# A change to a kernel

A Trainium2 kernel in raw Bass. Each change is traced through the code before it is run; then its result is given, and at the end why.

## The inputs

From the reference program:

~~~python
kernel_name = 'mk_gps_d1_gnn_r32_85af66'
~~~

The reference program's inputs, by name, type and shape:

~~~text
x: float32 [3125, 256]
src: int32 [50000]
dst: int32 [50000]
L0_gnn_W1: float32 [256, 128]
L0_gnn_b1: float32 [128]
L0_gnn_W2: float32 [128, 256]
L0_gnn_b2: float32 [256]
L0_mix_t: float32 [4]
L0_mix_w_qkv: float32 [256, 384]
L0_mix_mem_kv: float32 [2, 4, 32, 4]
L0_mix_w_out: float32 [128, 256]
L0_mix_b_out: float32 [256]
L0_mix_g_out: float32 [256]
L0_mix_g_pre: float32 [256]
L0_ffn_router_w: float32 [8, 256]
L0_ffn_w1: float32 [8, 256, 256]
L0_ffn_b1: float32 [8, 256]
L0_ffn_w2: float32 [8, 256, 256]
L0_ffn_b2: float32 [8, 256]
~~~

## The kernel

This version passes the check below. Parts that the changes do not touch are left out, as marked.

~~~python
from contextlib import ExitStack
import concourse.bass as bass
from concourse import mybir
ALU = mybir.AluOpType
ACT = mybir.ActivationFunctionType
AX = mybir.AxisListType
F32 = mybir.dt.float32
BF16 = mybir.dt.bfloat16
F16 = mybir.dt.float16
F32R = mybir.dt.float32r
I32 = mybir.dt.int32
P = 128
NODES, DIM, HID, EDGES = 3125, 256, 128, 50000
HEADS, HEAD_DIM, MEM = 4, 32, 4
EXPERTS = 8
W = 5
PT = 125
C = 5
SLOTS = C * W
WINDOWS = NODES // W
EDGE_TILES = -(-EDGES // P)
TCH = -(-EDGE_TILES // P)
TLAST = EDGE_TILES - (TCH - 1) * P
STEPS = 1024
CH = STEPS // P
KEYS = SLOTS * W
NO_NODE = 4000
NO_KEY = 1000.0
UNIT = 8
GROUP = 4
GROUPS = P // GROUP
QKV = 3 * HID
assert EDGE_TILES + WINDOWS - 1 <= STEPS and SLOTS * PT == NODES
class Steps:
    def __init__(self, eng, sem):
        self.eng, self.sem, self.n, self.base = eng, sem, 0, 0
    def did(self, ins):
        ins.then_inc(self.sem, 1)
        self.n += 1
    def wait(self):
        self.eng.wait_ge(self.sem, self.base + self.n)
    def enter(self, i, per):
        self.start, self.per, self.base = self.n, per, i * per
    def leave(self, count):
        assert self.n - self.start == self.per, (self.n - self.start, self.per)
        self.n, self.base = self.start + count * self.per, 0
def gps_layer(nc, x, src, dst, gnn_w1, gnn_b1, gnn_w2, gnn_b2, w_qkv, mem_kv, w_out, b_out, g_out,
              g_pre, router_w, moe_w1, moe_b1, moe_w2, moe_b2, out, dbg=None):
    ctx = ExitStack()
    with ctx:
        def sb(name, shape, dt, scope=ctx):
            return scope.enter_context(nc.sbuf_tensor(name, shape, dt))
        def sem(name):
            return ctx.enter_context(nc.semaphore(name))
        psA, psB, psC, psD = (ctx.enter_context(nc.psum_tensor(f"ps{n}", [P, 1024], F32)) for n in "ABCD")
        ident = sb("ident", [P, P], F32)
# ... lines 57 to 64 left out
        acc = sb("acc", [P, SLOTS, DIM], F32)
        hs = sb("hs", [P, SLOTS, HID], F32)
        dinv = sb("dinv", [P, SLOTS], F32)
        key = sb("key", [P, STEPS + P + 2 * UNIT], BF16)
        brow = sb("brow", [P, STEPS + P + 2 * UNIT], BF16)
        ones_row = sb("ones_row", [1, P], F32)
        hs_max = sb("hs_max", [P, 1], F32)
        top_hs = sb("top_hs", [1, 4], F32)
        scale = sb("scale", [P, 2], F32)
        sel = sb("sel", [P, CH, WINDOWS], F16)
        b1_all = sb("b1_all", [P, HID], F32)
        b2_all = sb("b2_all", [P, DIM], F32)
        w2g = sb("w2g", [P, DIM], F32)
        stats = sb("stats", [P, SLOTS, 6], F32)
        mv = sb("mv", [P, SLOTS, 2], F32)
        rstd = sb("rstd", [P, SLOTS], F32)
        small = sb("small", [P, 4, SLOTS], F32)
        wr = sb("wr", [P, 2, EXPERTS], F32)
        rw_nat = sb("rw_nat", [EXPERTS, DIM], F32)
        eb2 = sb("eb2", [EXPERTS, DIM], F32)
        eb1_nat = sb("eb1_nat", [2 * EXPERTS, P], F32)
        eb1 = sb("eb1", [P, 2 * EXPERTS], F32)
        comb = sb("comb", [P, SLOTS, EXPERTS], F32)
        with ExitStack() as st:
# ... lines 89 to 147 left out
                w_raw = sb("w_raw", [P, 2, EXPERTS, 2, DIM], F32, raw)
            w_lo = sb("w_lo", [P, 2, EXPERTS, 2, DIM], F32R, st)
            tok = sb("tok", [P, W, DIM], F32, st)
            tokT_hi = sb("tokT_hi", [P, 2, SLOTS * PT], F32R, st)
            tokT_lo = sb("tokT_lo", [P, 2, SLOTS * PT], F32R, st)
# ... lines 153 to 158 left out
            logit = sb("logit", [P, SLOTS, EXPERTS], F32, st)
# ... lines 160 to 163 left out
            combT = sb("combT", [EXPERTS, 2, 4 * PT], F32, st)
        pads = sem("pads")
        consts = sem("consts")
        in_edges = sem("in_edges")
        in_x = sem("in_x")
        in_w = sem("in_w")
        in_moe = sem("in_moe")
        v_ = sem("vector_steps")
        a_ = sem("scalar_steps")
        ident_ok = sem("ident_ok")
        q_ready = sem("q_ready")
        q_spread = sem("q_spread")
        q_used = sem("q_used")
# ... lines 177 to 213 left out
        tok_ok = sem("tok_ok")
        tok_added = sem("tok_added")
        tt_hi = sem("tt_hi")
        tt_lo = sem("tt_lo")
# ... lines 218 to 223 left out
        wr_ok = sem("wr_ok")
# ... lines 225 to 238 left out
        hs_ok = sem("hs_ok")
        hs_hi = sem("hs_hi")
        hs_lo = sem("hs_lo")
        max_ok = sem("max_ok")
        max_in = sem("max_in")
# ... lines 244 to 254 left out
        block = ctx.enter_context(nc.Block())
        TOKEN_PARTS = ((0, 0, W, psA[:, 0:W * P]), (1, 0, 3, psA[:, W * P:8 * P]), (1, 3, W, psC[:, 512:512 + 2 * P]))
# ... lines 257 to 259 left out
        def _(sp):
            full = (TCH - 1) * P
            n_last = EDGES // P - full
            tail = EDGES - (EDGES // P) * P
            sp.wait_ge(pads, 3)
            for e_sb, e in ((e_dst, dst), (e_src, src)):
                sp.dma_start(e_sb[:, 0:TCH - 1, :], e[0:full * P].rearrange("(c p e) -> p c e", p=P, e=P)).then_inc(in_edges, 16)
                sp.dma_start(e_sb[0:n_last, TCH - 1, :], e[full * P:(full + n_last) * P].rearrange("(p e) -> p e", e=P)).then_inc(in_edges, 16)
                sp.dma_start(e_sb[n_last:n_last + 1, TCH - 1, 0:tail], e[(full + n_last) * P:EDGES].rearrange("(p e) -> p e", p=1)).then_inc(in_edges, 16)
            ends = dst[0:(EDGES // P) * P].rearrange("(t e) -> t e", e=P)[:, P - 1:P]
            sp.dma_start(prev_dst[1:P, 0:1], ends[0:P - 1, :], allow_slow_non_contiguous=True).then_inc(in_edges, 16)
            for c in range(1, TCH):
                k = P if c < TCH - 1 else TLAST
                sp.dma_start(prev_dst[0:k, c:c + 1], ends[c * P - 1:c * P - 1 + k, :],
                             allow_slow_non_contiguous=True).then_inc(in_edges, 16)
            for lo, hi in ((0, 112), (112, PT)):
                sp.dma_start(acc_v[lo:hi], x_v[lo:hi]).then_inc(in_x, 16)
            loads = [
                (wcat[:, :, 0:HID], gnn_w1.rearrange("(k p) f -> p k f", p=P)),
# ... lines 279 to 291 left out
                (eb1_nat[:, :], moe_b1.rearrange("e (h p) -> (e h) p", p=P)),
            ]
            for to, frm in loads:
                sp.dma_start(to, frm).then_inc(in_w, 16)
            assert len(loads) == 15
            sp.wait_ge(summed, 2 * CH + 1)
            for i, w in enumerate((moe_w1, moe_w2)):
                sp.dma_start(w_raw[:, i, :, :, :].rearrange("p e k f -> p (e k) f"), w.rearrange("e (k p) f -> p (e k) f", p=P)).then_inc(in_moe, 16)
            out_v = out.rearrange("(c p m) f -> p c (m f)", p=PT, m=W)
            for c in range(C):
                group = min((W * c + W - 1) // 4, 6)
                sp.wait_ge(y_free, 2 + EXPERTS * (group + 1))
                for lo, hi in ((0, 112), (112, PT)):
                    sp.dma_start(out_v[lo:hi, c], acc_v[lo:hi, c]).then_inc(s_out, 16)
            sp.wait_ge(s_out, 32 * C)
            if dbg:
                for n, (wait, ap, to) in enumerate(dbg(locals_)):
                    if n == 0:
                        sp.wait_ge(*wait)
                    sp.dma_start(to, ap).then_inc(s_dbg, 16)
                sp.wait_ge(s_dbg, 16 * (n + 1))
        IN_W = 16 * 15
        IN_EDGES = 16 * 10
        @block.gpsimd
        def _(pool):
# ... lines 317 to 329 left out
            for i in range(2):
                pool.wait_ge(w_hi_ok, i + 1)
                pool.tensor_tensor(w_lo[:, i], w_raw[:, i], w_hi[:, i].bitcast(F32), ALU.subtract).then_inc(w_lo_ok, 1)
        CONSTS = 9
        @block.vector
        def _(v):
# ... lines 336 to 340 left out
            st.did(v.tensor_scalar(prev_w[:], prev_dst[:], 1.0 / W, -0.4, ALU.mult, ALU.add))
            v.tensor_scalar(ident[:], ident_row[:], ident_col[:], None, ALU.is_equal).then_inc(ident_ok, 1)
            st.wait()
            st.did(v.scalar_tensor_tensor(q_r[:], dst_w[:], -float(W), e_dst[:], ALU.mult, ALU.add))
# ... lines 345 to 358 left out
            st.wait()
            v.nop().then_inc(q_ready, 1)
            v.wait_ge(q_spread, 1)
            v.tensor_tensor(outside[:], psA[:], iota_s[:], ALU.not_equal).then_inc(q_used, 1)
# ... lines 363 to 397 left out
            for n in range(SLOTS):
                v.tensor_scalar(xn[0:PT, n, :], acc[0:PT, n, :], mv[0:PT, n, 0:1], rstd[0:PT, n:n + 1],
                                ALU.subtract, ALU.mult).then_inc(xn_ok, 1)
            v.wait_ge(in_w, IN_W)
            for k in range(2):
# ... lines 403 to 413 left out
            v.wait_ge(proj_q, SLOTS)
            v.tensor_reduce(kmax[0:PT, :], qkv[0:PT, :, HID:2 * HID].rearrange("p n f -> p f n"), AX.X, ALU.max).then_inc(mixdve, 1)
            v.tensor_reduce(kmax_col[:, 1:2], mem_k[:], AX.X, ALU.max).then_inc(mixdve, 1)
            v.wait_ge(mixpe, 1)
            st.did(v.tensor_reduce(kmax_col[:, 0:1], psA[:, 0:PT], AX.X, ALU.max))
# ... lines 419 to 421 left out
            st.wait()
            v.tensor_scalar(kmax_mat[:], ident[:], 0.0, kmax_col[:, 0:1], ALU.mult, ALU.add).then_inc(mixdve, 1)
            qv = qkv[0:PT, :, 0:HID].rearrange("p n (h d) -> p n h d", h=HEADS)
            qr = qred[0:PT, :].rearrange("p (n h) -> p n h", h=HEADS)
            qr_b = qr.unsqueeze(3).to_broadcast([PT, SLOTS, HEADS, HEAD_DIM])
            st.did(v.tensor_reduce(qr, qv, AX.X, ALU.max))
            st.wait()
            v.tensor_tensor(qv, qv, qr_b, ALU.subtract).then_inc(qs_ok, 1)
            v.wait_ge(mixpe, 2)
            kv_ = qkv[0:PT, :, HID:2 * HID]
            v.tensor_tensor(kv_, kv_, psA[0:PT, 256:256 + HID].unsqueeze(1).to_broadcast([PT, SLOTS, HID]),
                            ALU.subtract).then_inc(mixdve, 1)
            v.tensor_copy(memvT[:, 0:P], psB[0:MEM, 256:256 + P]).then_inc(mixdve, 1)
            st.did(v.tensor_copy(memkT[:], psB[0:MEM, 0:P]))
            st.wait()
            v.tensor_tensor(memkT[:], memkT[:], psA[0:MEM, 256:256 + HID], ALU.subtract).then_inc(mixdve, 1)
            v.memset(memvT[:, P:P + 1], 1.0).then_inc(mixdve, 1)
            v.memset(ctx_m[:], 0.0).then_inc(mixdve, 1)
# ... lines 440 to 452 left out
            for h in range(HEADS):
                s = slice(h * HEAD_DIM, (h + 1) * HEAD_DIM)
                v.tensor_scalar(ctx_m[s, s], ctx_sb[s, s], zinv[s, :], HEAD_DIM ** -0.5, ALU.mult, ALU.mult).then_inc(mixdve, 1)
            v.wait_ge(mixpe, 4)
            v.tensor_copy(ctxT[:], psB[:, 0:P]).then_inc(mixdve, 1)
            v.wait_ge(wr_in, 1)
            v.tensor_copy(wr[:], psD[:, 0:2 * EXPERTS].rearrange("p (k e) -> p k e", k=2)).then_inc(wr_ok, 1)
            v.tensor_copy(eb1[:], psD[:, 128:128 + 2 * EXPERTS]).then_inc(wr_ok, 1)
            v.wait_ge(mixpe, 5)
            v.tensor_copy(wmix[:], psB[:, 256:256 + DIM]).then_inc(mixdve, 1)
            for n in range(SLOTS):
                v.wait_ge(mo_in, n + 1)
                v.tensor_tensor(mix[0:PT, n, :], psC[0:PT, 512 * (n % 2):512 * (n % 2) + DIM], bout_all[0:PT, :], ALU.add).then_inc(mo_ok, 1)
            v.wait_ge(mss_ok, 1)
            st.did(v.tensor_scalar(small[0:PT, 3, :], small[0:PT, 3, :], 1e-12, 1.0 / DIM ** 0.5, ALU.max, ALU.mult))
# ... lines 468 to 475 left out
            st.wait()
            v.tensor_tensor(acc[0:PT], acc[0:PT], b2_all[0:PT, :].unsqueeze(1).to_broadcast([PT, SLOTS, DIM]), ALU.add).then_inc(mixdone, 1)
            def hot_unit(slot, column):
                cols = bass.ds(column, UNIT)
                for hot, n, val in ((hot_b, P, brow), (hot_k, KEYS, key)):
                    v.tensor_tensor(hot[:, slot], iota_j[:, 0:n, :].unsqueeze(1).to_broadcast([P, 2, n, GROUP]),
                                    val[:, cols].rearrange("p (g s) -> p g s", g=2).unsqueeze(2).to_broadcast([P, 2, n, GROUP]),
                                    ALU.is_equal).then_inc(hot_ready, 1)
            def make_scale(layer):
                st.did(v.tensor_reduce(hs_max[0:PT, :], hs[0:PT].rearrange("p n f -> p (n f)"), AX.X, ALU.max,
                                       apply_absolute_value=True))
                st.wait()
                v.nop().then_inc(max_ok, 1)
                v.wait_ge(max_in, layer + 1)
                st.did(v.tensor_reduce(top_hs[:, 0:1], psD[0:1, 768:768 + PT], AX.X, ALU.max))
                st.wait()
                st.did(v.tensor_scalar(top_hs[:, 0:1], top_hs[:, 0:1], 2.0 ** -90, None, ALU.max))
                st.wait()
                bits = top_hs[:, :].bitcast(I32)
                st.did(v.tensor_scalar(bits[:, 1:2], bits[:, 0:1], 0xFF << 23, None, ALU.bitwise_and))
                st.wait()
                st.did(v.tensor_scalar(bits[:, 2:3], bits[:, 1:2], -1.0, float((2 * 127 + 14) << 23), ALU.mult, ALU.add))
                st.did(v.tensor_scalar(bits[:, 3:4], bits[:, 1:2], float((14 - 7) << 23), None, ALU.subtract))
                st.wait()
                v.nop().then_inc(pow_ok, 1)
                v.wait_ge(pow_in, layer + 1)
                st.did(v.tensor_copy(scale[:, :], psD[:, 896:898]))
                st.wait()
                v.nop().then_inc(scale_ok, 1)
            def hs_low(c, n):
                v.wait_ge(hs_hi, n + 1)
                v.scalar_tensor_tensor(hs2[0:PT, bass.ds(W * c, W), 1, :], hs[0:PT, bass.ds(W * c, W), :], scale[0:PT, 0:1],
                                       hs2[0:PT, bass.ds(W * c, W), 0, :], ALU.mult, ALU.subtract).then_inc(hs_lo, 1)
            v.nop().then_inc(sums_free, 2)
            v.nop().then_inc(merge_used, 1)
            v.nop().then_inc(hs_ok, 1)
            v.nop().then_inc(g2_ok, 2)
            v.wait_ge(mixdone, 1)
            v.wait_ge(proj_h, SLOTS)
            st.wait()
            def hot_units(count, chunk, first, g):
                with v.Fori(0, count) as i:
                    for u in range(2):
                        v.wait_ge(built, 4 * i + 2 * (first + u + 1) + g)
                        hot_unit(u, 2 * UNIT * i + P * chunk + UNIT * (first + u))
            hot_units(9, 0, 0, 0)
            make_scale(0)
            with v.Fori(0, C) as c:
                hs_low(c, c)
            for layer in range(2):
                k0, g0 = CH * layer, GROUPS * (1 + CH * layer)
                def two_chunks(kp, last):
                    for par in range(2):
                        if not (last and par):
                            hot_units(7 if last else 8, 2 * kp + par + 1, 2, 2 * GROUPS * kp + (g0 + GROUPS * par))
                        v.wait_ge(hi_ok, 2 * kp + (k0 + par + 1))
                        hi_p, lo_p = (part2[:, part, bass.ds(2 * kp + par, 1), :].rearrange("p a f -> p (a f)") for part in range(2))
                        v.scalar_tensor_tensor(lo_p, (psB, psC)[par][:, 0:W * HID], 1.0 / P, hi_p, ALU.mult, ALU.subtract).then_inc(sums_free, 1)
                with v.Fori(0, CH // 2 - layer) as kp:
                    two_chunks(kp, False)
                if layer:
                    two_chunks(CH // 2 - 1, True)
                def post_of(c):
                    dv = dinv[0:PT, bass.ds(W * c, W)].unsqueeze(2).to_broadcast([PT, W, HID])
                    v.wait_ge(merged, c + (C * layer + 1))
                    v.scalar_tensor_tensor(post_v, psD[0:PT, 0:W * HID].rearrange("p (d f) -> p d f", d=W), scale[0:PT, 1:2],
                                           hs[0:PT, bass.ds(W * c, W), :], ALU.mult, ALU.add).then_inc(merge_used, 1)
                    v.wait_ge(merge_used, c + (C * layer + 2))
                    return dv
                post_v = post[0:PT, :].rearrange("p (d f) -> p d f", d=W)
                if layer == 0:
                    with v.Fori(0, C) as c:
                        st.enter(c, 2)
                        v.wait_ge(hs_ok, c + 1)
                        dv = post_of(c)
                        st.did(v.tensor_tensor(post_v, post_v, dv, ALU.mult))
                        st.wait()
                        st.did(v.tensor_tensor(post_v, post_v, b1_all[0:PT, :].unsqueeze(1).to_broadcast([PT, W, HID]), ALU.add))
                        st.wait()
                        v.scalar_tensor_tensor(hs[0:PT, bass.ds(W * c, W), :], post_v, 0.0, dv, ALU.max, ALU.mult).then_inc(hs_ok, 1)
                        st.leave(C)
                    v.wait_ge(hs_ok, C + 1)
                    make_scale(1)
                    with v.Fori(0, C) as c:
                        hs_low(c, c + C)
            def token_low(c):
                v.wait_ge(tt_hi, 3 * c + 3)
                for k, d0, d1, ps in TOKEN_PARTS:
                    cols = bass.ds(W * PT * c + PT * d0, PT * (d1 - d0))
                    v.tensor_tensor(tokT_lo[:, k, cols].rearrange("p (d q) -> p d q", q=PT), ps.rearrange("p (d q) -> p d q", q=P)[:, :, 0:PT],
                                    tokT_hi[:, k, cols].bitcast(F32).rearrange("p (d q) -> p d q", q=PT), ALU.subtract).then_inc(tt_lo, 1)
            def block(c, before):
                if before is not None:
                    v.wait_ge(at_in, c + 1)
                    v.wait_ge(tok_ok, c)
                dv = post_of(c)
                v.tensor_tensor(post_v, post_v, dv, ALU.mult).then_inc(post_ok, 1)
                a = acc[0:PT, bass.ds(W * c, W), :]
                if before is not None:
                    b = acc[0:PT, bass.ds(W * before, W), :]
                    v.tensor_tensor(b, b, tok[0:PT], ALU.add).then_inc(tok_added, 1)
                v.wait_ge(g2_in, c + 2)
                v.tensor_tensor(a[:, 0:4, :], psB[0:PT, :].rearrange("p (d f) -> p d f", d=4), a[:, 0:4, :], ALU.add).then_inc(g2_ok, 1)
                v.tensor_tensor(a[:, 4:5, :], psC[0:PT, 0:DIM].rearrange("p (d f) -> p d f", d=1), a[:, 4:5, :], ALU.add).then_inc(g2_ok, 1)
                v.wait_ge(g2_ok, 2 * c + 4)
                for d in range(W):
                    st.did(v.bn_stats(stats[0:PT, d, :], a[:, d, :]))
                st.wait()
                for d in range(W):
                    st.did(v.bn_aggr(mv[0:PT, d, :], stats[0:PT, d, :]))
                st.wait()
                v.tensor_scalar(small[0:PT, 2, 0:W], mv[0:PT, 0:W, 1], 1e-5, None, ALU.add).then_inc(var_ok, 1)
                if before is not None:
                    token_low(before)
                v.wait_ge(std_ok, c + 2)
                st.did(v.reciprocal(rstd[0:PT, 0:W], small[0:PT, 3, 0:W]))
                st.wait()
                if before is not None:
                    v.wait_ge(tok_added, c)
                for d in range(W):
                    ins = v.tensor_scalar(tok[0:PT, d, :], a[:, d, :], mv[0:PT, d, 0:1], rstd[0:PT, d:d + 1], ALU.subtract, ALU.mult)
                    if d < W - 1:
                        st.did(ins)
                ins.then_inc(tok_ok, 1)
            layer = 1
            v.nop().then_inc(tt_lo, 6)
            block(0, None)
            with v.Fori(0, C - 1) as i:
                st.enter(i, 3 * W)
                block(i + 1, i)
                st.leave(C - 1)
            v.wait_ge(tok_ok, C)
            st.did(v.tensor_tensor(acc[0:PT, W * (C - 1):SLOTS, :], acc[0:PT, W * (C - 1):SLOTS, :], tok[0:PT], ALU.add))
            token_low(C - 1)
            v.wait_ge(logit_in, 1)
            st.did(v.tensor_copy(logit[0:PT], psD[0:PT, 512:512 + SLOTS * EXPERTS].rearrange("p (n e) -> p n e", e=EXPERTS)))
            st.wait()
            for n in range(SLOTS):
                st.did(v.max(top[0:PT, n, :], logit[0:PT, n, :]))
            st.wait()
            for n in range(SLOTS):
                st.did(v.max_index(topi[0:PT, n, :], top[0:PT, n, :], logit[0:PT, n, :]))
            v.tensor_tensor(prob[0:PT], logit[0:PT], top[0:PT, :, 0:1].to_broadcast([PT, SLOTS, EXPERTS]), ALU.subtract).then_inc(lg_ok, 1)
            st.wait()
            for j in range(2):
# ... lines 621 to 640 left out
            def add_bias2(g, n0, tiles):
                v.wait_ge(eb_in, g + 1)
                a = acc[0:PT, bass.ds(n0, tiles), :]
                v.tensor_tensor(a, a, (psC, psD)[g % 2][0:PT, 0:DIM * tiles].rearrange("p (t f) -> p t f", f=DIM), ALU.add).then_inc(eb_ok, 1)
            st.wait()
            for g in range(7):
                add_bias2(g, 4 * g, 4 if g < 6 else 1)
            v.wait_ge(eb_ok, 7)
            def take(base, n0, tiles, f):
                v.wait_ge(down, base + (f + 3))
                v.wait_ge(y_free, base + (f + 2))
                for t in range(tiles):
                    a = acc[0:PT, bass.ds(n0 + t, 1), :].rearrange("p a f -> p (a f)")
                    cw = comb[0:PT, bass.ds(n0 + t, 1), f:f + 1].rearrange("p a e -> p (a e)")
                    y = v.scalar_tensor_tensor(a, (psC, psD)[f % 2][0:PT, DIM * t:DIM * t + DIM], cw, a, ALU.mult, ALU.add)
                y.then_inc(y_free, 1)
            def expert_group(base, n0, tiles, size):
                for e in range(EXPERTS + 1):
                    if e < EXPERTS:
                        v.wait_ge(down, base + (e + 1))
                        for h in range(2):
                            v.wait_ge(h_hi_ok, 2 * base + (2 * e + h + 1))
                            v.tensor_tensor(h_lo[:, e % 2, h, 0:size], g_sb[:, e % 2, h, 0:size], h_hi[:, e % 2, h, 0:size].bitcast(F32),
                                            ALU.subtract).then_inc(h_lo_ok, 1)
                    if e:
                        take(base, n0, tiles, e - 1)
            v.nop().then_inc(y_free, 2)
            v.nop().then_inc(h_lo_ok, 4)
            with v.Fori(0, 6) as g:
                expert_group(EXPERTS * g, 4 * g, 4, 4 * PT)
            expert_group(6 * EXPERTS, 24, 1, PT + 1)
        @block.tensor
        def _(pe):
# ... lines 674 to 701 left out
            def transposes(n):
                pe.wait_ge(xn_ok, n + 1)
                if n >= 2:
                    pe.wait_ge(xt_ok, n - 1)
                for k in range(2):
                    m = pe.transpose(psB[:, 512 * (n % 2) + P * k:512 * (n % 2) + P * k + PT], xn[0:PT, n, P * k:P * k + P], ident[0:PT, 0:PT])
                m.then_inc(xt_in, 1)
            def project(n):
                if n == 0:
                    pe.wait_ge(wcat_ok, 2)
                pe.wait_ge(xt_ok, n + 1)
                if n >= 2:
                    pe.wait_ge(proj_h, n - 1)
                    pe.wait_ge(proj_q, n - 1)
                for k in range(2):
                    m = pe.matmul(psC[0:PT, 512 * (n % 2):512 * (n % 2) + 512], xnT[:, n % 2, k, :], wcat[:, k, :], start=(k == 0), stop=(k == 1))
                m.then_inc(proj, 1)
# ... lines 719 to 736 left out
            pe.wait_ge(mixdve, 13)
            pe.transpose(psB[:, 0:P], ctx_m[:], ident[:, :]).then_inc(mixpe, 1)
            pe.wait_ge(mixdve, 14)
            pe.matmul(psB[:, 256:256 + DIM], ctxT[:], wout[:], start=True, stop=True).then_inc(mixpe, 1)
            pe.wait_ge(qs_ok, 2)
            def q_transpose(n):
                if n >= 2:
                    pe.wait_ge(qt_ok, n - 1)
                pe.transpose(psD[:, 512 * (n % 2):512 * (n % 2) + PT], qkv[0:PT, n, 0:HID], ident[0:PT, 0:PT]).then_inc(qt_in, 1)
            for k in range(2):
                pe.transpose(psD[:, EXPERTS * k:EXPERTS * k + EXPERTS], rw_nat[:, P * k:P * k + P], ident[0:EXPERTS, 0:EXPERTS])
            pe.transpose(psD[:, 128:128 + 2 * EXPERTS], eb1_nat[:], ident[0:2 * EXPERTS, 0:2 * EXPERTS]).then_inc(wr_in, 1)
            pe.wait_ge(mixpe, 5)
            pe.wait_ge(mixdve, 15)
            pe.wait_ge(wr_ok, 2)
            q_transpose(0)
            for n in range(SLOTS):
# ... lines 754 to 756 left out
                if n >= 2:
                    pe.wait_ge(mo_ok, n - 1)
                pe.matmul(psC[0:PT, 512 * (n % 2):512 * (n % 2) + DIM], qT[:, n % 2, :], wmix[:], start=True, stop=True).then_inc(mo_in, 1)
            def build(g, j, slot):
                if j % 2 == 0:
                    pe.wait_ge(hot_ready, g + 2)
                bank = 512 * (j % 2)
                for q in range(GROUP):
                    m = pe.matmul(psA[:, bank + KEYS * q:bank + KEYS * q + KEYS], hot_b[:, slot, j % 2, :, q], hot_k[:, slot, j % 2, :, q],
                                  start=True, stop=True)
                m.then_inc(built, 1)
            def add_slot(par, a, start):
                ca = counts5[0:PT, par, a, :, :]
                ha = hs2[0:PT, a, :, :]
                for d in range(W):
                    for part in range(2):
                        m = pe.matmul((psB, psC)[par][:, HID * d:HID * d + HID], ca[:, d, :], ha[:, part, :],
                                      start=start and part == 0 and d % 4 == 0, stop=part == 1, skip_group_check=True)
                return m
            def merge(c, used):
                pe.wait_ge(merge_used, used)
                for lo, hi in ((0, 512), (512, W * HID)):
                    for k in range(CH):
                        for part in range(2):
                            m = pe.matmul(psD[0:PT, lo:hi], sel[:, k, bass.ds(PT * c, PT)], part2[:, part, k, lo:hi],
                                          start=(k == 0 and part == 0), stop=(k == CH - 1 and part == 1))
                m.then_inc(merged, 1)
            pe.nop().then_inc(built, 4)
            pe.nop().then_inc(down, 2)
            pe.wait_ge(consts, 9)
            pe.nop().then_inc(at_in, 1)
            pe.nop().then_inc(g2_in, 1)
            pe.nop().then_inc(summed, 1)
            pe.wait_ge(mo_ok, SLOTS)
            with pe.Fori(0, 8) as i:
                for j in range(4):
                    pe.wait_ge(counts_ok, 4 * i + j + 1)
                    build(4 * i + j, j, j // 2)
            for layer in range(2):
                k0, g0 = CH * layer, GROUPS * (1 + CH * layer)
                pe.wait_ge(max_ok, layer + 1)
                pe.transpose(psD[0:1, 768:768 + PT], hs_max[0:PT, :], ident[0:PT, 0:PT]).then_inc(max_in, 1)
                pe.wait_ge(pow_ok, layer + 1)
                pe.matmul(psD[:, 896:898], ones_row[:, :], top_hs[:, 2:4], start=True, stop=True).then_inc(pow_in, 1)
                pe.wait_ge(hs_lo, C * (layer + 1))
                def two_chunks(kp, last):
                    for par in range(2):
                        pe.wait_ge(counts_ok, 2 * GROUPS * kp + (g0 + GROUPS * par + 2))
                        pe.wait_ge(sums_free, 2 * kp + (k0 + par + 1))
                        add_slot(par, 0, True)
                        due = 1
                        for j in range(0 if last and par else GROUPS):
                            g = 2 * GROUPS * kp + (g0 + GROUPS * par + j)
                            pe.wait_ge(counts_ok, g + 1)
                            build(g, j, j // 2 % 2)
                            while GROUPS * due < (SLOTS - 2) * (j + 1):
                                add_slot(par, due, False)
                                due += 1
                        for a in range(due, SLOTS):
                            m = add_slot(par, a, False)
                        m.then_inc(summed, 1)
                with pe.Fori(0, CH // 2 - layer) as kp:
                    two_chunks(kp, False)
# ... lines 820 to 822 left out
                if layer == 0:
                    with pe.Fori(0, C) as c:
                        merge(c, c + 1)
            def post_transposes(c):
                pe.wait_ge(post_ok, c + 1)
                pe.wait_ge(tt_lo, 3 * c + 3)
                for d in range(W):
                    m = pe.transpose(psA[:, P * d:P * d + PT], post[0:PT, HID * d:HID * d + HID], ident[0:PT, 0:PT])
                m.then_inc(at_in, 1)
            def times_w2(c):
                pe.wait_ge(at_ok, c + 1)
                pe.wait_ge(g2_ok, 2 * c + 2)
                for d in range(W):
                    o = psB[0:PT, DIM * d:DIM * d + DIM] if d < 4 else psC[0:PT, 0:DIM]
                    m = pe.matmul(o, aggT[:, d, 0:PT], w2g[:], start=True, stop=True)
                m.then_inc(g2_in, 1)
            def token_transposes(c):
                pe.wait_ge(tok_ok, c + 1)
                pe.wait_ge(tt_lo, 3 * c + 6)
                for j in range(2 * W):
                    o = psA[:, P * j:P * j + PT] if j < 8 else psC[:, 512 + P * (j - 8):512 + P * (j - 8) + PT]
                    m = pe.transpose(o, tok[0:PT, j % W, P * (j // W):P * (j // W) + P], ident[0:PT, 0:PT])
                m.then_inc(tt_in, 1)
            def logits(c):
                pe.wait_ge(tt_lo, 3 * c + 9)
                for n in range(W * c, W * c + W):
                    for k in range(2):
                        for part in range(2):
                            m = pe.matmul(psD[0:PT, 512 + EXPERTS * n:512 + EXPERTS * n + EXPERTS],
                                          (tokT_hi, tokT_lo)[part][:, k, PT * n:PT * n + PT].bitcast(F32), wr[:, k, :],
                                          start=(k == 0 and part == 0), stop=(k == 1 and part == 1))
                return m
            merge(0, C + 1)
            merge(1, C + 2)
            post_transposes(0)
            times_w2(0)
            with pe.Fori(0, C - 2) as i:
                merge(i + 2, i + (C + 3))
                post_transposes(i + 1)
                times_w2(i + 1)
                token_transposes(i)
            post_transposes(C - 1)
            times_w2(C - 1)
            token_transposes(C - 2)
            for c in range(C - 1):
                logits(c)
            token_transposes(C - 1)
            logits(C - 1).then_inc(logit_in, 1)
            def comb_transposes(g, tiles):
                if g == 0:
                    pe.wait_ge(comb_ok, 1)
                if g >= 2:
                    pe.wait_ge(ct_ok, g - 1)
                for t in range(tiles):
                    m = pe.transpose(psA[0:EXPERTS, 512 * (g % 2) + PT * t:512 * (g % 2) + PT * t + PT], comb[0:PT, 4 * g + t, :], ident[0:PT, 0:PT])
                m.then_inc(ct_in, 1)
            def bias2(g, tiles):
                pe.wait_ge(ct_ok, g + 1)
                if g >= 2:
                    pe.wait_ge(eb_ok, g - 1)
                for t in range(tiles):
                    m = pe.matmul((psC, psD)[g % 2][0:PT, DIM * t:DIM * t + DIM], combT[:, g % 2, PT * t:PT * t + PT], eb2[:], start=True, stop=True)
                m.then_inc(eb_in, 1)
            comb_transposes(0, 4)
            for g in range(7):
                if g < 6:
                    comb_transposes(g + 1, 4 if g < 5 else 1)
                bias2(g, 4 if g < 6 else 1)
            THREE = ((0, 0), (0, 1), (1, 0))
            def up(E, cols, size, e):
                pe.wait_ge(g_ok, 2 * E + 2)
                for h in range(2):
                    for i, (a, b) in enumerate(THREE):
                        for k in range(2):
                            m = pe.matmul((psA, psB)[e % 2][:, 512 * h:512 * h + size], (w_hi, w_lo)[a][:, 0, e, k, P * h:P * h + P],
                                          (tokT_hi, tokT_lo)[b][:, k, bass.ds(cols, size)], start=(i == 0 and k == 0), stop=(i == 2 and k == 1))
                    m.then_inc(upped, 1)
# ... lines 900 to 920 left out
        def _(act):
# ... lines 922 to 949 left out
            for n in range(SLOTS):
                act.wait_ge(qt_in, n + 1)
                if n >= 2:
                    act.wait_ge(mo_in, n - 1)
                act.copy(qT[:, n % 2, :], psD[:, 512 * (n % 2):512 * (n % 2) + PT]).then_inc(qt_ok, 1)
                if n >= 1:
                    act.wait_ge(mo_ok, n)
# ... lines 957 to 963 left out
            act.activation(small[0:PT, 3, :], small[0:PT, 2, :], ACT.Sqrt).then_inc(mss_ok, 1)
            act.nop().then_inc(counts_ok, 2)
            act.nop().then_inc(g_ok, 4)
            act.preload_act_table(ACT.Copy)
            def take_counts(g, par, j, col):
                act.wait_ge(built, g + 5)
                act.copy(counts[:, par, :, bass.ds(col, GROUP)].rearrange("p j s -> p s j"),
                         psA[:, 512 * (j % 2):512 * (j % 2) + GROUP * KEYS].rearrange("p (s j) -> p s j", s=GROUP)).then_inc(counts_ok, 1)
            def hs_high(layer):
                act.wait_ge(scale_ok, layer + 1)
                with act.Fori(0, C) as c:
                    act.activation(hs2[0:PT, bass.ds(W * c, W), 0, :], hs[0:PT, bass.ds(W * c, W), :], ACT.Copy, scale=scale[0:PT, 0:1]).then_inc(hs_hi, 1)
            with act.Fori(0, 8) as i:
                for j in range(4):
                    take_counts(4 * i + j, 0, j, 4 * GROUP * i + GROUP * j)
            hs_high(0)
            for layer in range(2):
# ... lines 981 to 983 left out
                def two_chunks(kp, last):
                    for par in range(2):
                        if not (last and par):
                            act.wait_ge(summed, 2 * kp + (k0 + par + 1))
                            with act.Fori(0, 8) as i:
                                for j in range(4):
                                    take_counts(2 * GROUPS * kp + 4 * i + (g0 + GROUPS * par + j), 1 - par, j, 4 * GROUP * i + GROUP * j)
                        act.wait_ge(summed, 2 * kp + (k0 + par + 2))
                        act.activation(part2[:, 0, bass.ds(2 * kp + par, 1), :].rearrange("p a f -> p (a f)"), (psB, psC)[par][:, 0:W * HID],
                                       ACT.Copy, scale=1.0 / P).then_inc(hi_ok, 1)
# ... lines 994 to 997 left out
                if layer == 0:
                    hs_high(1)
            def agg_copy(c):
                act.wait_ge(at_in, c + 2)
                act.wait_ge(g2_in, c + 1)
                act.copy(aggT[:, :, 0:PT], psA[:, 0:W * P].rearrange("p (d q) -> p d q", d=W)[:, :, 0:PT]).then_inc(at_ok, 1)
            def std(c):
                act.wait_ge(var_ok, c + 2)
                act.activation(small[0:PT, 3, 0:W], small[0:PT, 2, 0:W], ACT.Sqrt).then_inc(std_ok, 1)
            def token_high(c):
                act.wait_ge(tt_in, c + 1)
                for k, d0, d1, ps in TOKEN_PARTS:
                    act.copy(tokT_hi[:, k, bass.ds(W * PT * c + PT * d0, PT * (d1 - d0))].rearrange("p (d q) -> p d q", q=PT),
                             ps.rearrange("p (d q) -> p d q", q=P)[:, :, 0:PT]).then_inc(tt_hi, 1)
            def weights_high(i):
                act.wait_ge(in_moe, 32)
                act.copy(w_hi[:, i], w_raw[:, i]).then_inc(w_hi_ok, 1)
            agg_copy(0)
            std(0)
            weights_high(0)
            with act.Fori(0, C - 1) as i:
                agg_copy(i + 1)
                token_high(i)
                std(i + 1)
            token_high(C - 1)
            weights_high(1)
            act.wait_ge(lg_ok, 1)
            act.activation(prob[0:PT], prob[0:PT], ACT.Exp).then_inc(ex_ok, 1)
            for g in range(7):
                size = PT * (4 if g < 6 else 1)
# ... lines 1028 to 1031 left out
            act.preload_act_table(ACT.Gelu)
            act.wait_ge(wr_ok, 2)
            def hidden(base, size):
                for e in range(EXPERTS):
                    act.wait_ge(down, base + (e + 1))
                    for h in range(2):
                        E = 2 * base + (2 * e + h + 1)
                        act.wait_ge(upped, E)
                        act.wait_ge(h_lo_ok, E)
                        act.activation(g_sb[:, e % 2, h, 0:size], (psA, psB)[e % 2][:, 512 * h:512 * h + size], ACT.Gelu,
                                       bias=eb1[:, 2 * e + h:2 * e + h + 1]).then_inc(g_ok, 1)
                    for h in range(2):
                        act.wait_ge(g_ok, 2 * base + (2 * e + h + 5))
                        act.copy(h_hi[:, e % 2, h, 0:size], g_sb[:, e % 2, h, 0:size]).then_inc(h_hi_ok, 1)
# ... lines 1046 to 1048 left out
_INS = ['x', 'src', 'dst', 'L0_gnn_W1', 'L0_gnn_b1', 'L0_gnn_W2', 'L0_gnn_b2', 'L0_mix_w_qkv', 'L0_mix_mem_kv', 'L0_mix_w_out',
        'L0_mix_b_out', 'L0_mix_g_out', 'L0_mix_g_pre', 'L0_ffn_router_w', 'L0_ffn_w1', 'L0_ffn_b1', 'L0_ffn_w2', 'L0_ffn_b2']
_OUTS = [((NODES, DIM), 'float32')]
def kernel(**inputs):
# ... lines 1053 to 1058 left out
    for name in _INS:
        a = _np.ascontiguousarray(inputs[name])
        arrays[f"in_{name}_dram"] = a
        args.append(nc.dram_tensor(f"in_{name}_dram", a.shape, _mybir.dt.from_np(a.dtype), kind="ExternalInput").ap())
    for i, (shape, dtype) in enumerate(_OUTS):
        dt = _mybir.dt.from_np(_np.dtype(dtype))
        args.append(nc.dram_tensor(f"out_{i}_dram", shape, dt, kind="ExternalOutput").ap())
# ... lines 1066 to 1070 left out
~~~

## The check

Each version is built for the chip and then run in the instruction-level simulator with its race detector on. The run must end, and the outputs must be finite and agree with the reference within bounds. A version can fail by a data race, a semaphore race, a deadlock, NaN or inf, wrong values, a read of memory that it has not written, or a refusal by the build. The simulator fills memory that was never written with NaN and refuses most reads of bytes that still belong to an earlier tile.

## Change 1, to the kernel above

~~~diff
--- before.py
+++ after.py
@@ -68,7 +68,7 @@
         key = sb("key", [P, STEPS + P + 2 * UNIT], BF16)
         brow = sb("brow", [P, STEPS + P + 2 * UNIT], BF16)
         ones_row = sb("ones_row", [1, P], F32)
-        hs_max = sb("hs_max", [P, 1], F32)
+        hs_max = sb("hs_max", [P, C + 1], F32)
         top_hs = sb("top_hs", [1, 4], F32)
         scale = sb("scale", [P, 2], F32)
         sel = sb("sel", [P, CH, WINDOWS], F16)
@@ -79,7 +79,8 @@
         mv = sb("mv", [P, SLOTS, 2], F32)
         rstd = sb("rstd", [P, SLOTS], F32)
         small = sb("small", [P, 4, SLOTS], F32)
-        wr = sb("wr", [P, 2, EXPERTS], F32)
+        wr_hi = sb("wr_hi", [P, 2, EXPERTS], F32R)
+        wr_lo = sb("wr_lo", [P, 2, EXPERTS], F32R)
         rw_nat = sb("rw_nat", [EXPERTS, DIM], F32)
         eb2 = sb("eb2", [EXPERTS, DIM], F32)
         eb1_nat = sb("eb1_nat", [2 * EXPERTS, P], F32)
@@ -167,7 +168,7 @@
         in_edges = sem("in_edges")
         in_x = sem("in_x")
         in_w = sem("in_w")
-        in_moe = sem("in_moe")
+        in_w1, in_w2 = sem("in_w1"), sem("in_w2")
         v_ = sem("vector_steps")
         a_ = sem("scalar_steps")
         ident_ok = sem("ident_ok")
@@ -295,8 +296,8 @@
                 sp.dma_start(to, frm).then_inc(in_w, 16)
             assert len(loads) == 15
             sp.wait_ge(summed, 2 * CH + 1)
-            for i, w in enumerate((moe_w1, moe_w2)):
-                sp.dma_start(w_raw[:, i, :, :, :].rearrange("p e k f -> p (e k) f"), w.rearrange("e (k p) f -> p (e k) f", p=P)).then_inc(in_moe, 16)
+            for i, w, loaded in ((0, moe_w1, in_w1), (1, moe_w2, in_w2)):
+                sp.dma_start(w_raw[:, i, :, :, :].rearrange("p e k f -> p (e k) f"), w.rearrange("e (k p) f -> p (e k) f", p=P)).then_inc(loaded, 16)
             out_v = out.rearrange("(c p m) f -> p c (m f)", p=PT, m=W)
             for c in range(C):
                 group = min((W * c + W - 1) // 4, 6)
@@ -456,7 +457,10 @@
             v.wait_ge(mixpe, 4)
             v.tensor_copy(ctxT[:], psB[:, 0:P]).then_inc(mixdve, 1)
             v.wait_ge(wr_in, 1)
-            v.tensor_copy(wr[:], psD[:, 0:2 * EXPERTS].rearrange("p (k e) -> p k e", k=2)).then_inc(wr_ok, 1)
+            wr_ps = psD[:, 0:2 * EXPERTS].rearrange("p (k e) -> p k e", k=2)
+            st.did(v.tensor_copy(wr_hi[:], wr_ps))
+            st.wait()
+            v.tensor_tensor(wr_lo[:], wr_ps, wr_hi[:].bitcast(F32), ALU.subtract).then_inc(wr_ok, 1)
             v.tensor_copy(eb1[:], psD[:, 128:128 + 2 * EXPERTS]).then_inc(wr_ok, 1)
             v.wait_ge(mixpe, 5)
             v.tensor_copy(wmix[:], psB[:, 256:256 + DIM]).then_inc(mixdve, 1)
@@ -482,8 +486,7 @@
                                     val[:, cols].rearrange("p (g s) -> p g s", g=2).unsqueeze(2).to_broadcast([P, 2, n, GROUP]),
                                     ALU.is_equal).then_inc(hot_ready, 1)
             def make_scale(layer):
-                st.did(v.tensor_reduce(hs_max[0:PT, :], hs[0:PT].rearrange("p n f -> p (n f)"), AX.X, ALU.max,
-                                       apply_absolute_value=True))
+                st.did(v.tensor_reduce(hs_max[0:PT, 0:1], hs_max[0:PT, 1:C + 1], AX.X, ALU.max))
                 st.wait()
                 v.nop().then_inc(max_ok, 1)
                 v.wait_ge(max_in, layer + 1)
@@ -519,6 +522,9 @@
                         v.wait_ge(built, 4 * i + 2 * (first + u + 1) + g)
                         hot_unit(u, 2 * UNIT * i + P * chunk + UNIT * (first + u))
             hot_units(9, 0, 0, 0)
+            st.did(v.tensor_reduce(hs_max[0:PT, 1:C + 1], hs[0:PT].rearrange("p (c d) f -> p c (d f)", d=W), AX.X, ALU.max,
+                                   apply_absolute_value=True))
+            st.wait()
             make_scale(0)
             with v.Fori(0, C) as c:
                 hs_low(c, c)
@@ -545,7 +551,7 @@
                 post_v = post[0:PT, :].rearrange("p (d f) -> p d f", d=W)
                 if layer == 0:
                     with v.Fori(0, C) as c:
-                        st.enter(c, 2)
+                        st.enter(c, 3)
                         v.wait_ge(hs_ok, c + 1)
                         dv = post_of(c)
                         st.did(v.tensor_tensor(post_v, post_v, dv, ALU.mult))
@@ -553,8 +559,11 @@
                         st.did(v.tensor_tensor(post_v, post_v, b1_all[0:PT, :].unsqueeze(1).to_broadcast([PT, W, HID]), ALU.add))
                         st.wait()
                         v.scalar_tensor_tensor(hs[0:PT, bass.ds(W * c, W), :], post_v, 0.0, dv, ALU.max, ALU.mult).then_inc(hs_ok, 1)
+                        v.wait_ge(hs_ok, c + 2)
+                        st.did(v.tensor_reduce(hs_max[0:PT, bass.ds(c + 1, 1)], hs[0:PT, bass.ds(W * c, W), :].rearrange("p d f -> p (d f)"),
+                                               AX.X, ALU.max))
                         st.leave(C)
-                    v.wait_ge(hs_ok, C + 1)
+                    st.wait()
                     make_scale(1)
                     with v.Fori(0, C) as c:
                         hs_low(c, c + C)
@@ -564,16 +573,16 @@
                     cols = bass.ds(W * PT * c + PT * d0, PT * (d1 - d0))
                     v.tensor_tensor(tokT_lo[:, k, cols].rearrange("p (d q) -> p d q", q=PT), ps.rearrange("p (d q) -> p d q", q=P)[:, :, 0:PT],
                                     tokT_hi[:, k, cols].bitcast(F32).rearrange("p (d q) -> p d q", q=PT), ALU.subtract).then_inc(tt_lo, 1)
-            def block(c, before):
-                if before is not None:
+            def post2(c):
+                if c:
                     v.wait_ge(at_in, c + 1)
-                    v.wait_ge(tok_ok, c)
                 dv = post_of(c)
                 v.tensor_tensor(post_v, post_v, dv, ALU.mult).then_inc(post_ok, 1)
-                a = acc[0:PT, bass.ds(W * c, W), :]
-                if before is not None:
-                    b = acc[0:PT, bass.ds(W * before, W), :]
-                    v.tensor_tensor(b, b, tok[0:PT], ALU.add).then_inc(tok_added, 1)
+            layer = 1
+            v.nop().then_inc(tt_lo, 6)
+            post2(0)
+            for c in range(C):
+                a = acc[0:PT, W * c:W * c + W, :]
                 v.wait_ge(g2_in, c + 2)
                 v.tensor_tensor(a[:, 0:4, :], psB[0:PT, :].rearrange("p (d f) -> p d f", d=4), a[:, 0:4, :], ALU.add).then_inc(g2_ok, 1)
                 v.tensor_tensor(a[:, 4:5, :], psC[0:PT, 0:DIM].rearrange("p (d f) -> p d f", d=1), a[:, 4:5, :], ALU.add).then_inc(g2_ok, 1)
@@ -585,30 +594,28 @@
                     st.did(v.bn_aggr(mv[0:PT, d, :], stats[0:PT, d, :]))
                 st.wait()
                 v.tensor_scalar(small[0:PT, 2, 0:W], mv[0:PT, 0:W, 1], 1e-5, None, ALU.add).then_inc(var_ok, 1)
-                if before is not None:
-                    token_low(before)
+                if c < C - 1:
+                    post2(c + 1)
+                if c:
+                    v.wait_ge(tok_ok, c)
+                    b = acc[0:PT, W * (c - 1):W * c, :]
+                    v.tensor_tensor(b, b, tok[0:PT], ALU.add).then_inc(tok_added, 1)
+                    token_low(c - 1)
                 v.wait_ge(std_ok, c + 2)
                 st.did(v.reciprocal(rstd[0:PT, 0:W], small[0:PT, 3, 0:W]))
                 st.wait()
-                if before is not None:
+                if c:
                     v.wait_ge(tok_added, c)
                 for d in range(W):
                     ins = v.tensor_scalar(tok[0:PT, d, :], a[:, d, :], mv[0:PT, d, 0:1], rstd[0:PT, d:d + 1], ALU.subtract, ALU.mult)
                     if d < W - 1:
                         st.did(ins)
                 ins.then_inc(tok_ok, 1)
-            layer = 1
-            v.nop().then_inc(tt_lo, 6)
-            block(0, None)
-            with v.Fori(0, C - 1) as i:
-                st.enter(i, 3 * W)
-                block(i + 1, i)
-                st.leave(C - 1)
             v.wait_ge(tok_ok, C)
             st.did(v.tensor_tensor(acc[0:PT, W * (C - 1):SLOTS, :], acc[0:PT, W * (C - 1):SLOTS, :], tok[0:PT], ALU.add))
             token_low(C - 1)
             v.wait_ge(logit_in, 1)
-            st.did(v.tensor_copy(logit[0:PT], psD[0:PT, 512:512 + SLOTS * EXPERTS].rearrange("p (n e) -> p n e", e=EXPERTS)))
+            st.did(v.tensor_copy(logit[0:PT], psC[0:PT, 768:768 + SLOTS * EXPERTS].rearrange("p (n e) -> p n e", e=EXPERTS)))
             st.wait()
             for n in range(SLOTS):
                 st.did(v.max(top[0:PT, n, :], logit[0:PT, n, :]))
@@ -795,14 +802,14 @@
             for layer in range(2):
                 k0, g0 = CH * layer, GROUPS * (1 + CH * layer)
                 pe.wait_ge(max_ok, layer + 1)
-                pe.transpose(psD[0:1, 768:768 + PT], hs_max[0:PT, :], ident[0:PT, 0:PT]).then_inc(max_in, 1)
+                pe.transpose(psD[0:1, 768:768 + PT], hs_max[0:PT, 0:1], ident[0:PT, 0:PT]).then_inc(max_in, 1)
                 pe.wait_ge(pow_ok, layer + 1)
                 pe.matmul(psD[:, 896:898], ones_row[:, :], top_hs[:, 2:4], start=True, stop=True).then_inc(pow_in, 1)
-                pe.wait_ge(hs_lo, C * (layer + 1))
                 def two_chunks(kp, last):
                     for par in range(2):
                         pe.wait_ge(counts_ok, 2 * GROUPS * kp + (g0 + GROUPS * par + 2))
                         pe.wait_ge(sums_free, 2 * kp + (k0 + par + 1))
+                        pe.wait_ge(hs_lo, C * layer + 1)
                         add_slot(par, 0, True)
                         due = 1
                         for j in range(0 if last and par else GROUPS):
@@ -810,6 +817,8 @@
                             pe.wait_ge(counts_ok, g + 1)
                             build(g, j, j // 2 % 2)
                             while GROUPS * due < (SLOTS - 2) * (j + 1):
+                                if due % W == 0:
+                                    pe.wait_ge(hs_lo, C * layer + due // W + 1)
                                 add_slot(par, due, False)
                                 due += 1
                         for a in range(due, SLOTS):
@@ -843,29 +852,27 @@
                     o = psA[:, P * j:P * j + PT] if j < 8 else psC[:, 512 + P * (j - 8):512 + P * (j - 8) + PT]
                     m = pe.transpose(o, tok[0:PT, j % W, P * (j // W):P * (j // W) + P], ident[0:PT, 0:PT])
                 m.then_inc(tt_in, 1)
+            THREE = ((0, 0), (0, 1), (1, 0))
             def logits(c):
                 pe.wait_ge(tt_lo, 3 * c + 9)
-                for n in range(W * c, W * c + W):
-                    for k in range(2):
-                        for part in range(2):
-                            m = pe.matmul(psD[0:PT, 512 + EXPERTS * n:512 + EXPERTS * n + EXPERTS],
-                                          (tokT_hi, tokT_lo)[part][:, k, PT * n:PT * n + PT].bitcast(F32), wr[:, k, :],
-                                          start=(k == 0 and part == 0), stop=(k == 1 and part == 1))
+                for d in range(W):
+                    out_cols = psC[0:PT, bass.ds(768 + EXPERTS * W * c + EXPERTS * d, EXPERTS)]
+                    for i, (a, b) in enumerate(THREE):
+                        for k in range(2):
+                            m = pe.matmul(out_cols, (tokT_hi, tokT_lo)[a][:, k, W * PT * c + PT * d:W * PT * c + PT * d + PT],
+                                          (wr_hi, wr_lo)[b][:, k, :], start=(i == 0 and k == 0), stop=(i == 2 and k == 1))
                 return m
             merge(0, C + 1)
-            merge(1, C + 2)
-            post_transposes(0)
-            times_w2(0)
-            with pe.Fori(0, C - 2) as i:
-                merge(i + 2, i + (C + 3))
-                post_transposes(i + 1)
-                times_w2(i + 1)
-                token_transposes(i)
-            post_transposes(C - 1)
-            times_w2(C - 1)
-            token_transposes(C - 2)
-            for c in range(C - 1):
-                logits(c)
+            for c in range(C):
+                post_transposes(c)
+                times_w2(c)
+                if c < C - 1:
+                    merge(c + 1, C + c + 2)
+                if c >= 2:
+                    logits(c - 2)
+                if c >= 1:
+                    token_transposes(c - 1)
+            logits(C - 2)
             token_transposes(C - 1)
             logits(C - 1).then_inc(logit_in, 1)
             def comb_transposes(g, tiles):
@@ -888,7 +895,6 @@
                 if g < 6:
                     comb_transposes(g + 1, 4 if g < 5 else 1)
                 bias2(g, 4 if g < 6 else 1)
-            THREE = ((0, 0), (0, 1), (1, 0))
             def up(E, cols, size, e):
                 pe.wait_ge(g_ok, 2 * E + 2)
                 for h in range(2):
@@ -1010,15 +1016,15 @@
                     act.copy(tokT_hi[:, k, bass.ds(W * PT * c + PT * d0, PT * (d1 - d0))].rearrange("p (d q) -> p d q", q=PT),
                              ps.rearrange("p (d q) -> p d q", q=P)[:, :, 0:PT]).then_inc(tt_hi, 1)
             def weights_high(i):
-                act.wait_ge(in_moe, 32)
+                act.wait_ge((in_w1, in_w2)[i], 16)
                 act.copy(w_hi[:, i], w_raw[:, i]).then_inc(w_hi_ok, 1)
-            agg_copy(0)
-            std(0)
-            weights_high(0)
-            with act.Fori(0, C - 1) as i:
-                agg_copy(i + 1)
-                token_high(i)
-                std(i + 1)
+            for c in range(C):
+                agg_copy(c)
+                std(c)
+                if c == 1:
+                    weights_high(0)
+                if c:
+                    token_high(c - 1)
             token_high(C - 1)
             weights_high(1)
             act.wait_ge(lg_ok, 1)
~~~

### Trace

1. The diff, in order.
- `hs_max` grows to [P, 6]; `wr` becomes `wr_hi`/`wr_lo` in F32R; `in_moe` splits into `in_w1`/`in_w2`, on SP and ACT.
- `wr_lo` is formed by a vector subtract from psD and `wr_hi`.
- `make_scale` reduces `hs_max` columns 1 to 5; the columns are filled before layer 0, and in the layer-0 loop with 3 steps per trip.
- `block` becomes `post2` plus an unrolled loop; logits move from psD 512 to psC 768.
- PE's `hs_lo` wait moves inside `two_chunks`; logits use three F32R products; PE and ACT loops are unrolled and reordered.

2. Size. `hs_max` adds 20 bytes and the wr pair 64 bytes per partition. The total cannot be formed; growth is small.

3. `wr`. `st.did(v.tensor_copy(wr_hi[:], wr_ps))`, then `st.wait()`, then the subtract. It has one PSUM and one SBUF input, which is legal for VectorE. `wr_ok` still reaches 2 (`wr_lo`, `eb1`), and `wr_hi` precedes both. PE waits `wr_ok` 2 before `q_transpose(0)` reuses psD, and logits come far later. Every printed read of `wr` is renamed.

4. `in_w1`/`in_w2`. Each semaphore has one DMA of 16 and ACT waits for 16, the full count. The SP gate `summed, 2 * CH + 1` is unchanged. No two in-flight DMAs now share a count.

5. `hs_max`. Before layer 0, 25 slots split as 5 by 5, output [125, 5], then `st.wait()`. In the loop: trip 0 waits `hs_ok` 2 after the nop's 1 plus its own write; trip 4 waits 6. Steps: multiply, add, reduce = 3, matching `st.enter(c, 3)`. Dropping absolute value is harmless if hs is nonnegative: it is `max(post, 0) * dv`, and dinv is a degree scale. `st.wait()` replaces `hs_ok, C + 1`, which the last trip already met. Column 0 goes to PE's transpose as [125, 1].

6. Is every slot of hs2 covered by a `hs_lo` wait? Slot 0 waits C*layer+1, covering slots 0 to 4. In the while loop, due 5, 10, 15, 20 wait +2, +3, +4, +5. With 32*due < 23*(j+1), j=31 leaves due at 23, so slots 23 and 24 follow the wait at 20. In the final half with no builds, due stays 1 and no later wait runs, but earlier chunks of layer 1 on the same queue already waited for C*2. `hs_low` itself waits `hs_hi`, so the high half is covered too.

7. Could starting earlier on PE collide? The sums go to psB/psC under `sums_free`, not psD, where scale is read. Layer 1 starts at `sums_free` 9: 2 + 7, so chunk 6 of psB has been read. The next psD write is merge, after all sums.

8. Does the new order deadlock? c=0: merge(0) needs `merge_used` 6 (1+5). `post2(0)` needs `merged` 6. post_transposes(0) needs `post_ok` 1, `tt_lo` 3 against 6. agg_copy(0) needs `at_in` 2; times_w2(0) gives `g2_in` 2. merge(1) needs `merge_used` 7, from post2(0). Vector c=0 raises `var_ok`, then post2(1) needs `at_in` 2 and `merged` 7, both available; std(0) follows.
c=1: post_transposes(1) needs `tt_lo` 6; times_w2(1) needs `g2_ok` 4, from vector c=0; merge(2) needs 8, from post2(1); token_transposes(0) needs `tok_ok` 1, from vector c=0. ACT does agg_copy(1), std(1), weights_high(0), token_high(0). Vector c=1 gives `var_ok` before needing token_high(0). No cycle.

9. c=2: post_transposes(2) needs `tt_lo` 9 = 6 + token_low(0), done in vector c=1. logits(0) needs 9; token_transposes(1) needs `tok_ok` 2 and 9. c=4: post_transposes(4) and logits(2) need 15, after token_low(2) in vector c=3; token_transposes(3) needs `tok_ok` 4. Then logits(3) at 18, token_transposes(4) at 18 with `tok_ok` 5, logits(4) at 21 = 6+15. All reachable.

10. psC bank 1 now holds token transposes at 512:768 and logits at 768:968. Does PE write it while ACT or DVE reads? logits(c-2) waits 3c+3, so token_low(c-2) has ended, and that followed token_high(c-2) through `tt_hi`. token_transposes(c-1) is issued after it. The last copy waits `logit_in`. The g2 adds read psC bank 0, a different bank. Each logits group closes before the next start, and bit clearing leaves data; the Trainium skill says first_mm clears bits, not data. bias2 into psC comes after `comb_ok`, which depends on the copied logits.

11. psA: post_transposes(c+1) waits 3c+6, so token_low(c-1) is over; token_transposes(c-1) follows times_w2(c), whose `at_ok` shows agg_copy(c) is over. psD: merge(c+1) waits `merge_used` C+c+2, which includes post2(c)'s read.

12. The removed `tok_ok` wait at the block start. Does bn_aggr(c+1) overwrite mv column 4 while the fifth tensor_scalar still reads it? That instruction raises only `tok_ok`. Before bn_aggr stands `st.wait()` on later bn_stats. VectorE's queue is strict FIFO by the Trainium skill's PSUM page. Completion of the later step covering earlier ones is also what `take` relies on, where only the last tile raises `y_free` and the next take rewrites all four. Ordered. rstd likewise is rewritten after that wait.

13. tok and post. tok is rewritten after `tok_added` c and `tt_hi`, so both DVE add and PE transpose are over. post is rewritten after `at_in` c+1. For c=0, make_scale(1)'s waits follow the last layer-0 read.

14. F32R logits: stationary [128, 125], moving [128, 8]; both operands come from F32R writes. Stationary starts at odd multiples of 125 elements are 4-byte aligned. Moving width 8 is even. The Trainium skill does not state a further width rule. The dropped lo·lo term is tiny. Output 8 columns stay in one bank.

15. Weighing: no fault was found. The riskiest access is the logits in psC bank 1 beside token transposes; `pe.wait_ge(tt_lo, 3 * c + 9)` closes it. Remaining doubt lies in the mv overwrite and the F32R shape rule. The forecast is a pass.

Verdict before the run: it passes the check (chance of passing: 85 in 100).

### Result

The version passed the check.

## Why change 1 passed

A near version failed with a semaphore race:

~~~text
SemaphoreRace: Activation (I-6982) waits for semaphore $105 in_moe >= 16, which can be met by SP (I-81) (incremented it to 16) and also by SP (I-82) (incremented it to 32): on hardware the wait may pass after either.
~~~

From that version to this one:

~~~diff
--- before.py
+++ after.py
@@ -169,5 +169,5 @@
         in_x = sem("in_x")
         in_w = sem("in_w")
-        in_moe = sem("in_moe")
+        in_w1, in_w2 = sem("in_w1"), sem("in_w2")
         v_ = sem("vector_steps")
         a_ = sem("scalar_steps")
@@ -297,6 +297,6 @@
             assert len(loads) == 15
             sp.wait_ge(summed, 2 * CH + 1)
-            for i, w in enumerate((moe_w1, moe_w2)):
-                sp.dma_start(w_raw[:, i, :, :, :].rearrange("p e k f -> p (e k) f"), w.rearrange("e (k p) f -> p (e k) f", p=P)).then_inc(in_moe, 16)
+            for i, w, loaded in ((0, moe_w1, in_w1), (1, moe_w2, in_w2)):
+                sp.dma_start(w_raw[:, i, :, :, :].rearrange("p e k f -> p (e k) f"), w.rearrange("e (k p) f -> p (e k) f", p=P)).then_inc(loaded, 16)
             out_v = out.rearrange("(c p m) f -> p c (m f)", p=PT, m=W)
             for c in range(C):
@@ -869,8 +869,8 @@
                 if c < C - 1:
                     merge(c + 1, C + c + 2)
+                if c >= 2:
+                    logits(c - 2)
                 if c >= 1:
                     token_transposes(c - 1)
-                if c >= 2:
-                    logits(c - 2)
             logits(C - 2)
             token_transposes(C - 1)
@@ -1017,5 +1017,5 @@
                              ps.rearrange("p (d q) -> p d q", q=P)[:, :, 0:PT]).then_inc(tt_hi, 1)
             def weights_high(i):
-                act.wait_ge(in_moe, 16 * (i + 1))
+                act.wait_ge((in_w1, in_w2)[i], 16)
                 act.copy(w_hi[:, i], w_raw[:, i]).then_inc(w_hi_ok, 1)
             for c in range(C):
~~~

The place most likely to break is the weight load. SP issues two DMAs, `moe_w1` into `w_raw[:, 0]` and `moe_w2` into `w_raw[:, 1]`, with no wait between them. ACT now wants the first alone. The kernel before the change used `act.wait_ge(in_moe, 32)`, the total of both, so order did not matter.

This version gives each DMA its own semaphore through `.then_inc(loaded, 16)`, and ACT waits with `act.wait_ge((in_w1, in_w2)[i], 16)`. Only one DMA can bring either count to 16.

The near version kept one `in_moe` and waited `16 * (i + 1)`. The message says `in_moe >= 16` can be met by I-81 and also by I-82. The Trainium skill's DMA page gives the rule: a queue does not order a later DMA's write after an earlier DMA's write, up to 16 engines each add 1, and two in flight on one semaphore can fill the count before the first has landed. `act.copy(w_hi[:, i], w_raw[:, i])` could then read stale weights; that harm on a chip is not run here.

The logits in psC columns 768 to 967 share a bank with the token transposes. `pe.wait_ge(tt_lo, 3 * c + 9)` holds them until the reads of that chunk have finished. The wait is the same in the near version; the diff also moves `logits(c - 2)` ahead of `token_transposes(c - 1)`, so that they are not issued beside the reads of the next chunk. The message does not concern that move.

The trace in hindsight. The forecast was right. Step 4 decided it: each semaphore has one DMA of 16, and "No two in-flight DMAs now share a count". Step 10 closes the other large risk: for `logits(c - 2)` the wait is 3c+3, which is 6 plus three for each of token_low(0) to token_low(c-2).



Step 5's "dinv is a degree scale" rests on lines left out. Step 12 leans in part on `take` doing the same, which is no rule. The pass shows that the checker accepts the mv overwrite, the F32R shapes of step 14, and the count chains of steps 8 and 9; it settles none of them for a chip.

To carry over. When a wait for the total of two DMAs in flight is split so that one load can be used early, check that each DMA has its own semaphore, since a partial count on a shared one does not say which DMA has landed.
